# A change to a kernel

A Trainium2 kernel in raw Bass for eight cores. Each change is traced through the code before it is run; then its result is given, and at the end why.

## The inputs

From the reference program:

~~~python
kernel_name = 'mk_flamingo_gated_d1_seqx_r8_2c33f2'
~~~

The reference program's inputs, by name, type and shape, before any split over the cores:

~~~text
x: float32 [128, 64, 128]
ctx_1024: float32 [128, 64, 128]
mask_BxS2_ff1: float32 [128, 64]
g_xattn: float32 [1]
g_ffn: float32 [1]
L0_xattn_wq: float32 [128, 128]
L0_xattn_bq: float32 [128]
L0_xattn_wk: float32 [128, 128]
L0_xattn_bk: float32 [128]
L0_xattn_wv: float32 [128, 128]
L0_xattn_bv: float32 [128]
L0_ffn_gate_w: float32 [16, 128]
L0_ffn_expert_bias: float32 [16]
L0_ffn_w1: float32 [16, 128, 128]
L0_ffn_w2: float32 [16, 128, 128]
L0_ffn_w3: float32 [16, 128, 128]
L0_ffn_sw1: float32 [128, 128]
L0_ffn_sw2: float32 [128, 128]
L0_ffn_sw3: float32 [128, 128]
~~~

## The kernel

This version passes the check below. Parts that the changes do not touch are left out, as marked.

~~~python
from contextlib import ExitStack
import numpy as np
import concourse.bass as bass
from concourse import mybir
F32 = mybir.dt.float32
F32R = mybir.dt.float32r
F16 = mybir.dt.float16
U32 = mybir.dt.uint32
ALU = mybir.AluOpType
ACT = mybir.ActivationFunctionType
AX_X = mybir.AxisListType.X
CORES = 8
BATCH_ALL, SEQ, DIM = 128, 64, 128
HEADS, DH = 16, 8
EXPERTS, TOP_K = 16, 4
BATCH = BATCH_ALL // CORES
TOKENS = BATCH * SEQ
TILES = TOKENS // 128
QT = 256
QB, QTILES = QT // SEQ, QT // 128
QUARTERS = TOKENS // QT
PROJ = ((0, 1), (1, 2), (2, 4))
CHUNKS = ((0, 2), (2, 4))
GROUPS, GH = 4, 4
PAIRS = HEADS // 2
TERMS = 3
SROWS = TERMS * 32 + 2
KROWS = SROWS + 2
VCOLS = 2 * DH + 1
STEPS = EXPERTS + 1
RING = 4
GATE_GROUPS = ((0, 1), (1, 3), (3, 7), (7, 11), (11, EXPERTS))
WARM = 7
SHIFT = 16.0
SHIFT_PAIR = float(np.full(2, SHIFT, np.float16).view(np.float32)[0])
SCALE = float(1.0 / np.sqrt(DH))
EPS = 1e-5
NEVER = 1e30
PIECES = ((0, 3), (3, 8), (8, 13), (13, STEPS))
PACK_A = {"wk3": GROUPS * 96, "bk3": GROUPS, "ident": 128}
PACK_B = {"wq3": GROUPS * 96, "wv": DIM, "bq3": GROUPS, "head": GH, "tanh_in": 2, "bv": DIM, "ebias": EXPERTS,
          "ids": EXPERTS, "gateT": EXPERTS, "wq": DIM, "wk": DIM, "bq": 1, "bk": 1}
def attend(q, fill):
    def ahead(step, quarter, *batches):
        if quarter >= QUARTERS:
            return []
        return [(step, quarter * QB + b) for b in batches] if batches else [(step, quarter)]
    n = 2 * QTILES * q
    early = q > 0
    third = ahead("scores", q + 1, 2) + ahead("max", q + 1, 2)
    fourth = ahead("scores", q + 1, 3) + ahead("max", q + 1, 3)
    slots = [[("st", n), ("st", n + 1)],
             [("st", n + 2)] + ahead("scores", q + 1, 0, 1) if q == 1 else third + [("st", n + 2)],
             ([("st", n + 3)] + third + fourth if q == 1 else fourth + [("st", n + 3)]) + ahead("neg", q + 1) + [("pv", n)],
             ahead("maxT", q + 1) + (ahead("diag", q + 2) if early else []),
             [("pv", n + 1), ("norm", 2 * q)],
             [("pv", n + 2)] + (ahead("scores", q + 2, 0) if early else []),
             [("pv", n + 3)] + (ahead("scores", q + 2, 1) if early else ahead("diag", q + 2)) +
             ([("norm", 2 * q + 1)] if q + 1 < QUARTERS else []),
             ahead("max", q + 2, 0, 1)]
    if q == 0:
        slots[2:4] = [fourth + [("st", n + 3)] + ahead("neg", q + 1), ahead("maxT", q + 1) + [("pv", n)]]
    if q == CHUNKS[0][1]:
        slots[1:4] = [third + fourth + ahead("neg", q + 1), [("st", n + 2)] + ahead("maxT", q + 1) + [("st", n + 3)], [("pv", n)]]
        slots[5:] = []
    return [step for i, slot in enumerate(slots) for step in slot + fill.get(i, [])]
def schedule():
    s = [("ln1_stats", 0), ("ln1_scale", 0), ("k_fast", 0), ("xT", 0), ("ln1_stats", 1), ("q_fast", 0), ("diag", 0)]
    s += [("q_slow", 1), ("k_slow", 1), ("q_rest", 1), ("k_rest", 1), ("q_stack", 1), ("k_stack", 1), ("scores", 0)]
    s += [("scores", 1), ("w_high", 0), ("max", 0), ("max", 1), ("scores", 2), ("scores", 3)]
    s += [("w_high", 1), ("w_high", 2), ("k_slow", 2), ("max", 2), ("max", 3)]
    s += [("neg", 0), ("maxT", 0), ("w_rest", 0), ("ln1_scale", 1), ("k_rest", 2), ("small", 0), ("v", 0), ("v_sum", 0), ("xT", 1)]
    s += [("q_slow", 2), ("v_split", 0), ("diag", 1), ("q_rest", 2)]
    s += attend(0, {0: [("scores", 4), ("scores", 5), ("max", 4), ("max", 5)],
                    3: [("q_stack", 2), ("k_stack", 2), ("v", 1), ("v_sum", 1)], 5: [("v_split", 1)], 6: [("w2_load", 0), ("w_rest", 1)]})
    s += attend(1, {0: [("w_rest", 2)], 2: [("v", 2)], 3: [("v_sum", 2), ("w2_high", 0), ("v_split", 2), ("ln2_stats", 0), ("w2_high", 1),
                                       ("w2_high", 2)]})
    s += attend(2, {1: [("ln2_stats", 1), ("w2_rest", 0), ("w2_rest", 1), ("w2_rest", 2)],
                    2: [("ln2_scale", 0), ("ln2_scale", 1)],
                    3: [("x2T", 0), ("x2T", 1), ("x2_rest", 0), ("x2_rest", 1)]})
    s += attend(3, {0: [("logits", 0)] + [("router", 0, part) for part in range(6)], 1: [("pv", 10), ("pv", 11)],
                    2: [("w_high", 3), ("gexp", 0), ("silu_table", 0), ("up", 0, 0), ("router", 0, 6), ("router", 0, 7)],
                    3: [("norm", 5), ("up", 0, 1), ("gateT", 0)], 5: [("up", 1, 0)]})
    table = {(0, 0): [("w_rest", 3)], (0, 1): [("w2_high", 3), ("norm", TILES - 1), ("ln2_stats", 2)],
             (0, 2): [("ln2_scale", 2), ("ln2_stats", 3)], (0, 3): [("ln2_scale", 3), ("w2_rest", 3)],
             (0, 4): [("x2T", 2)], (0, 5): [("x2_rest", 2), ("x2T", 3)], (0, 6): [("x2_rest", 3)],
             (0, 8): [("logits", 1), ("router", 1, 0), ("router", 1, 1)], (0, 9): [("router", 1, 2), ("router", 1, 3)],
             (0, 10): [("router", 1, 4)], (0, 11): [("router", 1, 5)],
             (0, 12): [("gexp", 1), ("router", 1, 6), ("router", 1, 7)], (0, 15): [("gateT", 1)],
             (1, 4): [("y", 0)], (1, 6): [("out", 0)]}
    for c in range(len(CHUNKS)):
        for step in range(STEPS):
            s += table.get((c, step), []) + [("ffn", c, step)]
    return s + [("downs", 1), ("y", 1), ("out", 1)]
def after(eng, sem, count):
    if count > 0:
        eng.wait_ge(sem, count)
def build(nc, x, ctxT, mask, pack_a, pack_b, w1T, w2T, w3T, out):
    with ExitStack() as ctx:
        def sb(name, shape, dt=F32):
            return ctx.enter_context(nc.sbuf_tensor(name, shape, dt))
        def sem(name):
            return ctx.enter_context(nc.semaphore(name))
        def sems(name, n):
            return [sem(f"{name}{i}") for i in range(n)]
        x_t = x.rearrange("b s d -> (b s) d").rearrange("(t p) d -> p t d", p=128)
        out_t = out.rearrange("b s d -> (b s) d").rearrange("(t p) d -> p t d", p=128)
        mask_scr = nc.dram_tensor("mask_scr", [2, TOKENS], F16, kind="Internal").ap()
        q_scr, k_scr = (nc.dram_tensor(n, [128, 2, TOKENS], F16, kind="Internal").ap() for n in ("q_scr", "k_scr"))
        gate_scr = nc.dram_tensor("gate_scr", [EXPERTS, TOKENS], F32, kind="Internal").ap()
        pack_a_s, pack_b_s = sb("pack_a_s", list(pack_a.shape)), sb("pack_b_s", list(pack_b.shape))
        const = {}
        for pack, widths in ((pack_a_s, PACK_A), (pack_b_s, PACK_B)):
            at = 0
            for name, width in widths.items():
                const[name] = pack[:, at:at + width]
                at += width
        wk3, bk3, ident = (const[n] for n in PACK_A)
        wq3, wv, bq3, head, tanh_in, bv, ebias, ids, gateT, wq, wk, bq, bk = (const[n] for n in PACK_B)
        id16 = sb("id16", [128, 128], F16)
        tanh_s, bv_s = sb("tanh_s", [128, 2]), sb("bv_s", [128, DIM])
        mask_s = sb("mask_s", [BATCH, SEQ])
        mask_h, mask_l = sb("mask_h", [BATCH, SEQ], F16), sb("mask_l", [BATCH, SEQ], F16)
# ... lines 124 to 129 left out
        att, x2, out_s = x1, xn, x_s
# ... lines 131 to 133 left out
        ctx_s, xnT = sb("ctx_s", [128, TOKENS]), sb("xnT", [128, TOKENS])
        LATE = TOKENS - QT * PROJ[0][1]
# ... lines 136 to 149 left out
        lg, biased, chosen, masked, shifted, gexp, gate = (
            sb(n, [128, TILES, EXPERTS]) for n in ("lg", "biased", "chosen", "masked", "shifted", "gexp", "gate"))
        top8, top8_at = sb("top8", [128, TILES, 8]), sb("top8_at", [128, TILES, 8], U32)
        top_at = sb("top_at", [128, TILES, 8])
        hit = sb("hit", [128, TOP_K, TILES, EXPERTS])
        top, gsum, ginv = (sb(n, [128, TILES]) for n in ("top", "gsum", "ginv"))
        gateTr = xnT[0:EXPERTS, :]
        CH = QT * max(b - a for a, b in CHUNKS)
        gated_hid = prob[2:4]
        silu, hid = ([m[:, 2 * i:2 * i + 2, :].rearrange("p r n -> p (r n)").bitcast(F32) for i in range(2)]
                          for m in (probs_l, probs_h))
        u_h, u_l = ([sb(f"{n}{i}", [128, CH], F32R) for i in range(3)] for n in ("u_h", "u_l"))
        gate_b = sb("gate_b", [128, EXPERTS, CH])
        STAGED = 3 * STEPS * 128
        staged = gate_b.rearrange("p e t -> p (e t)")[:, EXPERTS * CH - STAGED:]
        w1_in, w3_in, w2_in = (staged[:, i * STEPS * 128:(i + 1) * STEPS * 128].rearrange("p (e i) -> p e i", i=128)
                               for i in range(3))
        yT = v_s.rearrange("p t d -> p (t d)")[:, 0:CH]
        bank = [ctx.enter_context(nc.psum_tensor(f"bank{i}", [128, 512], F32)) for i in range(8)]
        H1, H3, Y, O, W, M = (0, 1), (2, 4), (3, 5), 4, (5, 6), 7
        K_BANKS = (0, 1, 2, 3)
        Q_BANKS = (4, 5, 6, 0)
        KEY_BANKS = (None, 7, 4)
        V_BANKS = (3, 2, 2)
        X2_BANKS = (2, 7, 5, 6)
        OUT_BANKS = (6, 7)
        def out_bank(t):
            return Y[0] if t % 2 else O
        d_pack_a, d_pack_b, d_mask, d_mask_scr, d_mask_k = (
            sem(n) for n in ("d_pack_a", "d_pack_b", "d_mask", "d_mask_scr", "d_mask_k"))
        d_x, d_ctx, d_out = sems("d_x", len(CHUNKS)), sems("d_ctx", len(PROJ)), sem("d_out")
        d_w1, d_w3, d_w2 = sems("d_w1_", len(PIECES)), sems("d_w3_", len(PIECES)), sem("d_w2")
        d_q_scr, d_q, d_k_scr, d_k = sem("d_q_scr"), sem("d_q"), sem("d_k_scr"), sem("d_k")
        d_max, d_scr = sems("d_max", QUARTERS), sem("d_scr")
        d_gate = sems("d_gate", len(GATE_GROUPS))
        c_tanh, c_mask, c_id16, c_gate, c_bv = (
            sem(f"c_{n}") for n in ("tanh", "mask", "id16", "gate", "bv"))
        z_stack, z_v, z_ones = sem("z_stack"), sem("z_v"), sem("z_ones")
        w_hi, w_lo, w2_hi, w2_lo = (sem(n) for n in ("w_hi", "w_lo", "w2_hi", "w2_lo"))
        ln_stats, ln_mv, ln_ve, ln_rs, ln_neg, ln_shift, ln1_xn, ln2_x2 = (
# ... lines 190 to 192 left out
        k3_mm, k3_hi, k3_lo, q3_mm, q3_hi, q3_lo = (
            sem(n) for n in ("k3_mm", "k3_hi", "k3_lo", "q3_mm", "q3_hi", "q3_lo"))
        q_mm, q_hi, q_lo, k_mm, k_hi, k_lo = (sem(n) for n in ("q_mm", "q_hi", "q_lo", "k_mm", "k_hi", "k_lo"))
# ... lines 196 to 199 left out
            sem(f"a_{n}") for n in ("st_mm", "p_exp", "p_lo", "pv_mm", "o_inv", "o_norm", "x1_add"))
        x2_t, x2_hi, x2_lo, lg_mm, r_chain, r_exp, g_done, g_t, g_c = (
            sem(f"r_{n}") for n in ("x2_t", "x2_hi", "x2_lo", "lg_mm", "chain", "exp", "done", "g_t", "g_c"))
        h1_mm, h3_mm, f_silu, f_hid, f_gated, f_uh, f_ul, w2_mm = (
            sem(f"f_{n}") for n in ("h1_mm", "h3_mm", "silu", "hid", "gated", "uh", "ul", "w2_mm"))
        y_c, y_t, y_out = sem("t_y_c"), sem("t_y_t"), sem("t_y_out")
        STACK = TERMS * 16
        LAST = STEPS * len(CHUNKS) - 1
        ROUTER, ROUTER_EXP = 13, 11
        def tiles(part):
            return range(part[0] * QTILES, part[1] * QTILES)
        def tile_slice(part):
            return slice(part[0] * QTILES, part[1] * QTILES)
        def cols(part):
            return slice(part[0] * QT, part[1] * QT)
        def width(part):
            return QT * (part[1] - part[0])
        def late(part):
            return slice(cols(part).start - width(PROJ[0]), cols(part).stop - width(PROJ[0]))
        def proj_of(q):
            return next(i for i, (a, b) in enumerate(PROJ) if a <= q < b)
        def chunk_of(q):
            return next(i for i, (a, b) in enumerate(CHUNKS) if a <= q < b)
        def expert(f):
            c, s = divmod(f, STEPS)
            return s - 1 if c == 0 else (s + 1) % STEPS - 1
        def gated_ready(eng, f):
            if expert(f) < 0:
                eng.wait_ge(f_hid, f + 1)
            else:
                eng.wait_ge(f_gated, gated(f + 1))
        def probs_done(eng, f):
            if f < 2:
                eng.wait_ge(pv_mm, 2 * TILES - RING + 2 * f + 2)
                eng.wait_ge(p_lo, 2 * TILES - 1 + f)
        def gated(f):
            return sum(expert(i) >= 0 for i in range(f))
        def v_view(m, t, b):
            return m[64 * b:64 * b + 64, t, :, b * VCOLS:b * VCOLS + 2 * DH]
        def v_rows(t, b):
            return v_s[64 * b:64 * b + 64, t, :].rearrange("p t (a d) -> p t a d", a=PAIRS)
        def half_tiles(c, half):
            a = CHUNKS[c][0] * QTILES + half * QTILES
            return slice(a, a + QTILES)
        def diag_slot(q):
            return slice(q % 2 * QB, q % 2 * QB + QB)
        def stack_batches(q):
            return q_stack[0:SROWS, :, q * QT:(q + 1) * QT].rearrange("r g (b n) -> r b g n", n=SEQ)
        def spread_maxima(eng, q):
            eng.wait_ge(m_c, q + 1)
            eng.dma_start(
                q_diag[SROWS:KROWS, diag_slot(q), :, :, :].rearrange("h b g (a j) s -> h (b g a) (j s)", j=2),
                maxT_s[:, q, :]).then_inc(d_max[q], 16)
        block = ctx.enter_context(nc.Block())
        @block.sync
        def _(sp):
            def load_x(i):
                sp.dma_start(x_s[:, tile_slice(CHUNKS[i]), :], x_t[:, tile_slice(CHUNKS[i]), :]).then_inc(d_x[i], 16)
            def load_ctx(i):
                sp.dma_start(ctx_s[:, cols(PROJ[i])], ctxT[:, cols(PROJ[i])]).then_inc(d_ctx[i], 16)
            def load_weights(n):
                a, b = PIECES[n]
                for w_in, w, landed in ((w1_in, w1T, d_w1[n]), (w3_in, w3T, d_w3[n])):
                    sp.dma_start(w_in[:, a:b, :], w.rearrange("p (e i) -> p e i", i=128)[:, a:b, :]).then_inc(landed, 16)
# ... lines 264 to 280 left out
            for step, n, *more in schedule():
# ... lines 282 to 286 left out
                if step in ("q_stack", "k_stack"):
# ... lines 288 to 292 left out
                    for r, part in enumerate(terms):
                        sp.dma_start(stack[32 * r:32 * r + 32, :, at],
                                     scr[:, part, at].rearrange("(g p) n -> p g n", p=32)).then_inc(landed, 16)
                if step == "maxT" and n > 1:
                    spread_maxima(sp, n)
                if step == "w2_load":
                    sp.wait_ge(d_max[1], 16)
                    sp.dma_start(w2_in[:, :, :], w2T.rearrange("p (e i) -> p e i", i=128)).then_inc(d_w2, 16)
                if step == "gateT":
                    at = cols(CHUNKS[n])
                    sp.wait_ge(g_c, n + 1)
                    sp.dma_start(gate_scr[:, at], gateTr[:, at]).then_inc(d_scr, 16)
                    sp.wait_ge(d_scr, 16 * (n + 1))
                    for experts, landed in zip(GATE_GROUPS, d_gate):
                        group = slice(*experts)
                        if n == 0 and group.stop * CH > EXPERTS * CH - STAGED:
                            sp.wait_ge(w_lo, 2 * len(PIECES))
                            if group.stop * CH > EXPERTS * CH - STAGED // 3:
                                sp.wait_ge(w2_lo, len(PIECES))
                        if n > 0:
                            sp.wait_ge(f_gated, EXPERTS * (n - 1) + group.stop)
                        sp.dma_start(gate_b[:, group, :], gate_scr[group, at].partition_broadcast(128)).then_inc(landed, 16)
                if step == "out":
                    for half in range(2):
                        at = half_tiles(n, half)
                        sp.wait_ge(y_out, 2 * n + half + 1)
                        sp.dma_start(out_t[:, at, :], out_s[:, at, :]).then_inc(d_out, 16)
            sp.wait_ge(d_out, 2 * 16 * len(CHUNKS))
        @block.tensor
        def _(pe):
            frees = {}
            def take(i, semaphore, count):
                if i in frees:
                    pe.wait_ge(*frees[i])
                frees[i] = (semaphore, count)
                return bank[i]
            def down(f):
                c, s = divmod(f, STEPS)
                w = expert(f) + 1
                if s == 0:
                    take(Y[c], y_c, 2 * c + 2)
                if c == 0 and w in [a for a, _ in PIECES]:
                    pe.wait_ge(w2_lo, [a for a, _ in PIECES].index(w) + 1)
                pe.wait_ge(f_uh, f + 1)
                pe.matmul(bank[Y[c]][:, 0:CH], w2_h[:, w, :], u_h[f % 3][:, :], start=(s == 0), stop=False)
                pe.matmul(bank[Y[c]][:, 0:CH], w2_l[:, w, :], u_h[f % 3][:, :], start=False, stop=False)
                pe.wait_ge(f_ul, f + 1)
                pe.matmul(bank[Y[c]][:, 0:CH], w2_h[:, w, :], u_l[f % 3][:, :], start=False,
                          stop=(s == STEPS - 1)).then_inc(w2_mm, 1)
            taken = []
            def up(f, which):
                c, w = f // STEPS, expert(f) + 1
                at = cols(CHUNKS[c])
                if which == 0:
                    pe.wait_ge(x2_lo, CHUNKS[c][1])
                    if c == 0 and w in [a for a, _ in PIECES]:
                        pe.wait_ge(w_lo, 2 * [a for a, _ in PIECES].index(w) + 2)
                    dst, hi, lo, done = take(H1[f % 2], f_silu, f + 1), w1_h, w1_l, h1_mm
                else:
                    dst, hi, lo, done = take(H3[f % 2], f_hid, f + 1), w3_h, w3_l, h3_mm
                pe.matmul(dst[:, :], hi[:, w, :], x2_h[:, at], start=True, stop=False)
                pe.matmul(dst[:, :], lo[:, w, :], x2_h[:, at], start=False, stop=False)
                pe.matmul(dst[:, :], hi[:, w, :], x2_l[:, at], start=False, stop=True).then_inc(done, 1)
            pe.wait_ge(z_v, 1)
            for _ in range(WARM):
                pe.matmul(bank[M][:, :], v_l[:, 0, 0:4, :].rearrange("p a c -> p (a c)")[:, 0:128],
                          v_l.rearrange("p t a c -> p (t a c)")[:, 0:512], start=True, stop=True)
            for step, n, *more in schedule():
# ... lines 361 to 457 left out
                    last.then_inc(lg_mm, 1)
                if step == "gateT":
                    pe.wait_ge(g_done, n + 1)
                    dst = take(M, g_c, n + 1)
                    for i, t in enumerate(tiles(CHUNKS[n])):
                        last = pe.transpose(dst[0:EXPERTS, i * 128:(i + 1) * 128], gate[:, t, :], ident)
                    last.then_inc(g_t, 1)
                if step == "ffn":
                    s, = more
# ... lines 467 to 470 left out
                        down(f - 3)
                    if (f, 1) not in taken:
                        up(f, 1)
                if step == "up":
                    up(n, more[0])
                    taken.append((n, more[0]))
                if step == "downs":
                    for f in range(LAST - 3, LAST + 1):
                        down(f)
                if step == "out":
                    for half, i in enumerate(OUT_BANKS):
                        pe.wait_ge(y_c, 2 * n + half + 1)
                        dst = take(i, y_out, 2 * n + half + 1)
                        for j in range(QTILES):
                            t = half * QTILES + j
                            last = pe.transpose(dst[:, j * 128:(j + 1) * 128], yT[:, t * 128:(t + 1) * 128], ident)
                        last.then_inc(y_t, 1)
        @block.scalar
        def _(act):
# ... lines 490 to 493 left out
            def round_u(f):
                gated_ready(act, f)
                after(act, w2_mm, f - 2)
                act.activation(u_h[f % 3][:, :], gated_hid[f % 2][:, :], ACT.Copy).then_inc(f_uh, 1)
            for step, n, *more in schedule():
# ... lines 499 to 514 left out
                if step == "q_fast":
                    act.wait_ge(d_pack_b, 16)
                    for g in range(GROUPS):
                        act.wait_ge(q3_mm, g + 1)
                        act.activation(q_stack[0:96, g, cols(PROJ[0])], bank[Q_BANKS[g]][0:96, 0:width(PROJ[0])],
                                       ACT.Identity, bias=bq3[0:96, g:g + 1]).then_inc(q3_hi, 1)
                    act.activation(tanh_s[:, :], tanh_in, ACT.Tanh).then_inc(c_tanh, 1)
                if step == "w_high":
                    at = slice(*PIECES[n])
                    for w_in, hi, landed in ((w1_in, w1_h, d_w1[n]), (w3_in, w3_h, d_w3[n])):
                        act.wait_ge(landed, 16)
                        act.activation(hi[:, at, :], w_in[:, at, :], ACT.Copy).then_inc(w_hi, 1)
                if step == "w2_high":
                    at = slice(*PIECES[n])
# ... lines 529 to 554 left out
                if step == "x2T":
                    act.wait_ge(x2_t, n + 1)
                    act.activation(x2_h[:, n * QT:(n + 1) * QT], bank[X2_BANKS[n]][:, 0:QT], ACT.Copy).then_inc(x2_hi, 1)
                if step == "gexp":
                    at = tile_slice(CHUNKS[n])
                    act.wait_ge(r_chain, ROUTER * n + ROUTER_EXP)
                    act.activation(gexp[:, at, :], shifted[:, at, :], ACT.Silu if n else ACT.Exp).then_inc(r_exp, 1)
                if step == "gateT":
                    act.wait_ge(g_t, n + 1)
                    act.wait_ge(q3_lo, GROUPS)
                    act.wait_ge(q_mm, len(PROJ) - 1)
                    act.activation(gateTr[:, cols(CHUNKS[n])], bank[M][0:EXPERTS, 0:CH], ACT.Copy).then_inc(g_c, 1)
                if step == "ffn":
                    f = STEPS * n + more[0]
                    probs_done(act, f)
                    act.wait_ge(h1_mm, f + 1)
                    after(act, f_hid, f - 1)
                    act.activation(silu[f % 2][:, :], bank[H1[f % 2]][:, :], ACT.Silu).then_inc(f_silu, 1)
                    if f > 0:
                        round_u(f - 1)
# ... lines 575 to 587 left out
        def _(dve):
# ... lines 589 to 604 left out
            def normalise(part):
                dve.wait_ge(ln_rs, n_ln[0])
                for t in tiles(part):
                    last = dve.tensor_scalar(xn[:, t, :], x_s[:, t, :], mv[:, 0, t, 0:1], rs[:, 0, t:t + 1],
                                             ALU.subtract, ALU.mult)
                last.then_inc(ln1_xn, 1)
            n_chain = [0]
            def router(c, part):
                ts, nt = tile_slice(CHUNKS[c]), len(tiles(CHUNKS[c]))
                def link(ins):
                    ins.then_inc(r_chain, 1)
                    n_chain[0] += 1
                    dve.wait_ge(r_chain, n_chain[0])
                def over_tokens(a):
                    return a.unsqueeze(1).to_broadcast([128, nt, EXPERTS])
                def over_experts(a):
                    return a.unsqueeze(2).to_broadcast([128, nt, EXPERTS])
# ... lines 622 to 658 left out
                elif part == 7:
                    link(dve.tensor_reduce(gsum[:, ts], gexp[:, ts, :], AX_X, ALU.add))
                    link(dve.reciprocal(ginv[:, ts], gsum[:, ts]))
                    dve.tensor_tensor(gate[:, ts, :], gexp[:, ts, :], over_experts(ginv[:, ts]), ALU.mult).then_inc(g_done, 1)
            def rest_u(f):
                dve.wait_ge(f_uh, f + 1)
                dve.tensor_tensor(u_l[f % 3][:, :], gated_hid[f % 2][:, :], u_h[f % 3][:, :].bitcast(F32),
                                  ALU.subtract).then_inc(f_ul, 1)
            for step, n, *more in schedule():
                if step == "k_fast":
                    dve.wait_ge(d_mask, 16)
                    dve.tensor_scalar(mask_s[:, :], mask_s[:, :], -1.0, 10000.0 / SCALE / SHIFT, ALU.add,
                                      ALU.mult).then_inc(c_mask, 1)
                    dve.wait_ge(c_mask, 1)
                    dve.tensor_copy(mask_h[:, :], mask_s[:, :]).then_inc(c_mask, 1)
                    dve.wait_ge(c_mask, 2)
# ... lines 675 to 772 left out
                if step == "ffn":
                    s, = more
                    f = STEPS * n + s
                    probs_done(dve, f)
                    dve.wait_ge(h3_mm, f + 1)
                    dve.wait_ge(f_silu, f + 1)
                    if expert(f) < 0:
                        after(dve, f_ul, f - 1)
                        dst = gated_hid[f % 2]
                    else:
                        after(dve, f_gated, gated(f - 1))
                        dst = hid[f % 2]
                    dve.tensor_tensor(dst[:, :], silu[f % 2][:, :], bank[H3[f % 2]][:, :], ALU.mult).then_inc(f_hid, 1)
                    if f > 0:
                        rest_u(f - 1)
                if step == "downs":
                    rest_u(LAST)
                if step == "out":
                    for half, i in enumerate(OUT_BANKS):
                        at = half_tiles(n, half)
                        dve.wait_ge(y_t, 2 * n + half + 1)
                        dve.tensor_tensor(out_s[:, at, :], bank[i][:, 0:QT].rearrange("p (t d) -> p t d", d=DIM),
                                          x1[:, at, :], ALU.add).then_inc(y_out, 1)
        @block.gpsimd
        def _(pool):
            for m in (v_l, v_h):
                pool.memset(m.rearrange("p t a c -> p (t a c)").bitcast(F32), 0.0).then_inc(z_v, 1)
            pool.memset(mhalf[:, :], -0.5).then_inc(z_half, 1)
            pool.wait_ge(z_half, 1)
            for i, m in enumerate((q_stack, k_stack)):
                pool.memset(m[TERMS * 32:KROWS, :, :].rearrange("r g t -> r (g t)").bitcast(F32),
                            SHIFT_PAIR).then_inc(z_stack, 1)
                pool.wait_ge(z_stack, i + 1)
            n_ln = [0]
            def inverse_deviation(which, part):
                ts = tile_slice(part)
                n_ln[0] += 1
                pool.wait_ge(ln_ve, n_ln[0])
                pool.tensor_tensor(rs[:, which, ts], ve[:, which, ts], mhalf[:, 0:len(tiles(part))],
                                   ALU.pow).then_inc(ln_rs, 1)
            for step, n, *more in schedule():
                if step == "ln1_stats":
                    inverse_deviation(0, CHUNKS[n])
                if step == "ln2_stats":
                    inverse_deviation(1, (n, n + 1))
                    ts = tile_slice((n, n + 1))
                    pool.wait_ge(ln_rs, n_ln[0])
                    pool.wait_ge(ln_neg, n + 1)
                    pool.tensor_tensor(shift[:, ts], neg_mean[:, ts], rs[:, 1, ts], ALU.mult).then_inc(ln_shift, 1)
                if step == "xT" and n == 0:
                    pool.wait_ge(d_pack_a, 16)
                    pool.tensor_copy(id16[:, :], ident).then_inc(c_id16, 1)
                if step == "v_split":
                    at = tile_slice(PROJ[n])
                    pool.wait_ge(v_hi, n + 1)
                    for b in range(2):
                        pool.tensor_tensor(v_view(v_l, at, b), v_rows(at, b), v_view(v_h, at, b),
                                           ALU.subtract).then_inc(v_lo, 1)
                        pool.wait_ge(v_lo, 2 * n + b + 1)
                if step == "w_rest":
                    at = slice(*PIECES[n])
                    for i, (w_in, hi, lo) in enumerate(((w1_in, w1_h, w1_l), (w3_in, w3_h, w3_l))):
                        pool.wait_ge(w_hi, 2 * n + i + 1)
                        pool.tensor_tensor(lo[:, at, :], w_in[:, at, :], hi[:, at, :].bitcast(F32),
                                           ALU.subtract).then_inc(w_lo, 1)
                if step == "st":
                    pool.wait_ge(p_exp, n + 1)
                    after(pool, pv_mm, n + 1 - RING)
                    pool.tensor_tensor(prob_l[n % RING][:, :], prob[n % RING][:, :], prob_h[n % RING][:, :],
                                       ALU.subtract).then_inc(p_lo, 1)
                if step == "norm":
                    pool.wait_ge(o_norm, n + 1)
                    pool.tensor_tensor(x1[:, n, :], x_s[:, n, :], att[:, n, :], ALU.add).then_inc(x1_add, 1)
                if step == "ffn" and expert(STEPS * n + more[0]) >= 0:
                    f = STEPS * n + more[0]
                    e = expert(f)
                    for experts, landed in zip(GATE_GROUPS, d_gate):
                        if e == experts[0]:
                            pool.wait_ge(landed, 16 * (n + 1))
                    probs_done(pool, f)
                    pool.wait_ge(f_hid, f + 1)
                    after(pool, f_ul, f - 1)
                    pool.tensor_tensor(gated_hid[f % 2][:, :], hid[f % 2][:, :], gate_b[:, e, :], ALU.mult).then_inc(f_gated, 1)
def kernel(x, ctx_1024, mask_BxS2_ff1, g_xattn, g_ffn, L0_xattn_wq, L0_xattn_bq, L0_xattn_wk, L0_xattn_bk,
           L0_xattn_wv, L0_xattn_bv, L0_ffn_gate_w, L0_ffn_expert_bias, L0_ffn_w1, L0_ffn_w2, L0_ffn_w3,
           L0_ffn_sw1, L0_ffn_sw2, L0_ffn_sw3):
    import concourse.bacc as bacc
    from concourse.bass_utils import run_bass_kernel_spmd
    def turned(w, shared_w):
        w = np.concatenate([np.asarray(shared_w)[None], np.asarray(w)], 0)
        return w.transpose(2, 0, 1).reshape(w.shape[2], -1)
    def threefold(a):
        a = np.asarray(a).reshape(-1, GROUPS, 1, 32)
        return np.broadcast_to(a, (a.shape[0], GROUPS, TERMS, 32)).reshape(a.shape[0], -1)
    def spread(a):
        a = np.asarray(a).reshape(1, -1)
        return np.broadcast_to(a, (128, a.shape[1]))
    def padded(a):
        return np.concatenate([a, np.zeros((128 - a.shape[0], a.shape[1]), np.float32)], 0)
    rows = np.arange(SROWS)
    head_rows = np.where(rows[:, None] < 32 * TERMS, rows[:, None] % 32 // DH == np.arange(GH), True)
    parts = {
        "ident": np.eye(128, dtype=np.float32),
        "wk3": threefold(np.asarray(L0_xattn_wk).T), "wq3": threefold(np.asarray(L0_xattn_wq).T),
        "bk3": padded(threefold(np.asarray(L0_xattn_bk)[None]).reshape(GROUPS, -1).T),
        "bq3": padded(threefold(np.asarray(L0_xattn_bq)[None]).reshape(GROUPS, -1).T),
        "wq": np.asarray(L0_xattn_wq).T, "wk": np.asarray(L0_xattn_wk).T, "wv": np.asarray(L0_xattn_wv).T,
        "bq": np.asarray(L0_xattn_bq).reshape(DIM, 1), "bk": np.asarray(L0_xattn_bk).reshape(DIM, 1),
        "bv": spread(L0_xattn_bv), "ebias": spread(L0_ffn_expert_bias),
        "tanh_in": np.concatenate([spread(g_xattn), spread(g_ffn)], 1),
        "head": padded(head_rows.astype(np.float32)), "ids": spread(np.arange(EXPERTS, dtype=np.float32)),
        "gateT": np.asarray(L0_ffn_gate_w).T,
    }
    shared = {
        "pack_a": np.concatenate([parts[n] for n in PACK_A], 1),
        "pack_b": np.concatenate([parts[n] for n in PACK_B], 1),
        "w1T": turned(L0_ffn_w1, L0_ffn_sw1), "w2T": turned(L0_ffn_w2, L0_ffn_sw2),
        "w3T": turned(L0_ffn_w3, L0_ffn_sw3),
    }
    x, ctx_1024, mask = (np.asarray(a) for a in (x, ctx_1024, mask_BxS2_ff1))
    feeds = []
    for c in range(CORES):
        mine = slice(c * BATCH, (c + 1) * BATCH)
        own = {"x": x[mine], "ctxT": ctx_1024[mine].reshape(TOKENS, DIM).T, "mask": mask[mine]}
        feeds.append({name: np.ascontiguousarray(a) for name, a in {**own, **shared}.items()})
    nc = bacc.Bacc("TRN2", target_bir_lowering=False, num_devices=1)
    args = {name: nc.dram_tensor(f"in_{name}", a.shape, mybir.dt.from_np(a.dtype), kind="ExternalInput").ap()
            for name, a in feeds[0].items()}
    out = nc.dram_tensor("out_dram", (BATCH, SEQ, DIM), F32, kind="ExternalOutput").ap()
    build(nc, out=out, **args)
    arrays = [{f"in_{name}": a for name, a in f.items()} for f in feeds]
    r = run_bass_kernel_spmd(nc, arrays, core_ids=list(range(CORES)))
    return np.concatenate([r.results[c]["out_dram"] for c in range(CORES)], axis=0)
~~~

## The check

Each version is built for the chip and then run in the instruction-level simulator with its race detector on. The run must end, and the outputs must be finite and agree with the reference within bounds. A version can fail by a data race, a semaphore race, a deadlock, NaN or inf, wrong values, a read of memory that it has not written, or a refusal by the build. The simulator fills memory that was never written with NaN and refuses most reads of bytes that still belong to an earlier tile. The race detector takes semaphore waits and drains, with what follows from them, as order. Queue order serves between TensorE's matmuls and transposes, except in the row-tile case below; on another engine it does not order a compute instruction's write after an earlier compute instruction's read, whatever the distance. It also counts as data races, when nothing orders them, two engines on one PSUM bank and 32-partition quadrant, reads included; two matmuls from different row tiles of one tiling mode into one bank and quadrant; and two Pool instructions in which different Q7 cores both read or both write the same 16 partitions, the cores being counted from each operand's start partition. A wait on an engine's compute instruction covers its earlier compute instructions. Most reads of SBUF or PSUM bytes last written under another tensor's name are refused, padding included.

## Change 1, to the kernel above

~~~diff
--- before.py
+++ after.py
@@ -5,6 +5,7 @@
 F32 = mybir.dt.float32
 F32R = mybir.dt.float32r
 F16 = mybir.dt.float16
+BF16 = mybir.dt.bfloat16
 U32 = mybir.dt.uint32
 ALU = mybir.AluOpType
 ACT = mybir.ActivationFunctionType
@@ -29,7 +30,7 @@
 VCOLS = 2 * DH + 1
 STEPS = EXPERTS + 1
 RING = 4
-GATE_GROUPS = ((0, 1), (1, 3), (3, 7), (7, 11), (11, EXPERTS))
+GROWS = 3 * EXPERTS
 WARM = 7
 SHIFT = 16.0
 SHIFT_PAIR = float(np.full(2, SHIFT, np.float16).view(np.float32)[0])
@@ -39,7 +40,7 @@
 PIECES = ((0, 3), (3, 8), (8, 13), (13, STEPS))
 PACK_A = {"wk3": GROUPS * 96, "bk3": GROUPS, "ident": 128}
 PACK_B = {"wq3": GROUPS * 96, "wv": DIM, "bq3": GROUPS, "head": GH, "tanh_in": 2, "bv": DIM, "ebias": EXPERTS,
-          "ids": EXPERTS, "gateT": EXPERTS, "wq": DIM, "wk": DIM, "bq": 1, "bk": 1}
+          "ids": EXPERTS, "pick": EXPERTS, "gateT": EXPERTS, "wq": DIM, "wk": DIM, "bq": 1, "bk": 1}
 def attend(q, fill):
     def ahead(step, quarter, *batches):
         if quarter >= QUARTERS:
@@ -107,7 +108,6 @@
         out_t = out.rearrange("b s d -> (b s) d").rearrange("(t p) d -> p t d", p=128)
         mask_scr = nc.dram_tensor("mask_scr", [2, TOKENS], F16, kind="Internal").ap()
         q_scr, k_scr = (nc.dram_tensor(n, [128, 2, TOKENS], F16, kind="Internal").ap() for n in ("q_scr", "k_scr"))
-        gate_scr = nc.dram_tensor("gate_scr", [EXPERTS, TOKENS], F32, kind="Internal").ap()
         pack_a_s, pack_b_s = sb("pack_a_s", list(pack_a.shape)), sb("pack_b_s", list(pack_b.shape))
         const = {}
         for pack, widths in ((pack_a_s, PACK_A), (pack_b_s, PACK_B)):
@@ -116,8 +116,8 @@
                 const[name] = pack[:, at:at + width]
                 at += width
         wk3, bk3, ident = (const[n] for n in PACK_A)
-        wq3, wv, bq3, head, tanh_in, bv, ebias, ids, gateT, wq, wk, bq, bk = (const[n] for n in PACK_B)
-        id16 = sb("id16", [128, 128], F16)
+        wq3, wv, bq3, head, tanh_in, bv, ebias, ids, pick, gateT, wq, wk, bq, bk = (const[n] for n in PACK_B)
+        id16, idb = sb("id16", [128, 128], F16), sb("idb", [128, 128], BF16)
         tanh_s, bv_s = sb("tanh_s", [128, 2]), sb("bv_s", [128, DIM])
         mask_s = sb("mask_s", [BATCH, SEQ])
         mask_h, mask_l = sb("mask_h", [BATCH, SEQ], F16), sb("mask_l", [BATCH, SEQ], F16)
@@ -153,17 +153,15 @@
         top_at = sb("top_at", [128, TILES, 8])
         hit = sb("hit", [128, TOP_K, TILES, EXPERTS])
         top, gsum, ginv = (sb(n, [128, TILES]) for n in ("top", "gsum", "ginv"))
-        gateTr = xnT[0:EXPERTS, :]
+        gate3 = sb("gate3", [128, TILES, 3, EXPERTS], BF16)
+        gate3T = sb("gate3T", [GROWS, TOKENS], BF16)
+        rows_of = sb("rows_of", [GROWS, EXPERTS, 128], BF16)
         CH = QT * max(b - a for a, b in CHUNKS)
         gated_hid = prob[2:4]
         silu, hid = ([m[:, 2 * i:2 * i + 2, :].rearrange("p r n -> p (r n)").bitcast(F32) for i in range(2)]
                           for m in (probs_l, probs_h))
         u_h, u_l = ([sb(f"{n}{i}", [128, CH], F32R) for i in range(3)] for n in ("u_h", "u_l"))
-        gate_b = sb("gate_b", [128, EXPERTS, CH])
-        STAGED = 3 * STEPS * 128
-        staged = gate_b.rearrange("p e t -> p (e t)")[:, EXPERTS * CH - STAGED:]
-        w1_in, w3_in, w2_in = (staged[:, i * STEPS * 128:(i + 1) * STEPS * 128].rearrange("p (e i) -> p e i", i=128)
-                               for i in range(3))
+        w1_in, w3_in, w2_in = (sb(n, [128, STEPS, 128]) for n in ("w1_in", "w3_in", "w2_in"))
         yT = v_s.rearrange("p t d -> p (t d)")[:, 0:CH]
         bank = [ctx.enter_context(nc.psum_tensor(f"bank{i}", [128, 512], F32)) for i in range(8)]
         H1, H3, Y, O, W, M = (0, 1), (2, 4), (3, 5), 4, (5, 6), 7
@@ -171,8 +169,9 @@
         Q_BANKS = (4, 5, 6, 0)
         KEY_BANKS = (None, 7, 4)
         V_BANKS = (3, 2, 2)
-        X2_BANKS = (2, 7, 5, 6)
-        OUT_BANKS = (6, 7)
+        X2_BANKS = (2, 7, 7, 7)
+        G_BANKS, FREE_Y = ((6, 5), (6, 3)), 9
+        OUT_BANKS = ((3, 7), (7, 0))
         def out_bank(t):
             return Y[0] if t % 2 else O
         d_pack_a, d_pack_b, d_mask, d_mask_scr, d_mask_k = (
@@ -180,10 +179,9 @@
         d_x, d_ctx, d_out = sems("d_x", len(CHUNKS)), sems("d_ctx", len(PROJ)), sem("d_out")
         d_w1, d_w3, d_w2 = sems("d_w1_", len(PIECES)), sems("d_w3_", len(PIECES)), sem("d_w2")
         d_q_scr, d_q, d_k_scr, d_k = sem("d_q_scr"), sem("d_q"), sem("d_k_scr"), sem("d_k")
-        d_max, d_scr = sems("d_max", QUARTERS), sem("d_scr")
-        d_gate = sems("d_gate", len(GATE_GROUPS))
-        c_tanh, c_mask, c_id16, c_gate, c_bv = (
-            sem(f"c_{n}") for n in ("tanh", "mask", "id16", "gate", "bv"))
+        d_max = sems("d_max", QUARTERS)
+        c_tanh, c_mask, c_id16, c_idb, c_rows, c_gate, c_bv = (
+            sem(f"c_{n}") for n in ("tanh", "mask", "id16", "idb", "rows", "gate", "bv"))
         z_stack, z_v, z_ones = sem("z_stack"), sem("z_v"), sem("z_ones")
         w_hi, w_lo, w2_hi, w2_lo = (sem(n) for n in ("w_hi", "w_lo", "w2_hi", "w2_lo"))
         ln_stats, ln_mv, ln_ve, ln_rs, ln_neg, ln_shift, ln1_xn, ln2_x2 = (
@@ -200,12 +198,12 @@
             sem(f"a_{n}") for n in ("st_mm", "p_exp", "p_lo", "pv_mm", "o_inv", "o_norm", "x1_add"))
         x2_t, x2_hi, x2_lo, lg_mm, r_chain, r_exp, g_done, g_t, g_c = (
             sem(f"r_{n}") for n in ("x2_t", "x2_hi", "x2_lo", "lg_mm", "chain", "exp", "done", "g_t", "g_c"))
-        h1_mm, h3_mm, f_silu, f_hid, f_gated, f_uh, f_ul, w2_mm = (
-            sem(f"f_{n}") for n in ("h1_mm", "h3_mm", "silu", "hid", "gated", "uh", "ul", "w2_mm"))
+        h1_mm, h3_mm, g_mm, f_silu, f_hid, f_gated, f_uh, f_ul, w2_mm = (
+            sem(f"f_{n}") for n in ("h1_mm", "h3_mm", "g_mm", "silu", "hid", "gated", "uh", "ul", "w2_mm"))
         y_c, y_t, y_out = sem("t_y_c"), sem("t_y_t"), sem("t_y_out")
         STACK = TERMS * 16
         LAST = STEPS * len(CHUNKS) - 1
-        ROUTER, ROUTER_EXP = 13, 11
+        ROUTER, ROUTER_EXP = 17, 11
         def tiles(part):
             return range(part[0] * QTILES, part[1] * QTILES)
         def tile_slice(part):
@@ -232,6 +230,9 @@
             if f < 2:
                 eng.wait_ge(pv_mm, 2 * TILES - RING + 2 * f + 2)
                 eng.wait_ge(p_lo, 2 * TILES - 1 + f)
+        def gate_bank(f):
+            c, e = f // STEPS, expert(f)
+            return G_BANKS[c][e % 2 if c == 0 or e >= FREE_Y else 0]
         def gated(f):
             return sum(expert(i) >= 0 for i in range(f))
         def v_view(m, t, b):
@@ -298,20 +299,6 @@
                 if step == "w2_load":
                     sp.wait_ge(d_max[1], 16)
                     sp.dma_start(w2_in[:, :, :], w2T.rearrange("p (e i) -> p e i", i=128)).then_inc(d_w2, 16)
-                if step == "gateT":
-                    at = cols(CHUNKS[n])
-                    sp.wait_ge(g_c, n + 1)
-                    sp.dma_start(gate_scr[:, at], gateTr[:, at]).then_inc(d_scr, 16)
-                    sp.wait_ge(d_scr, 16 * (n + 1))
-                    for experts, landed in zip(GATE_GROUPS, d_gate):
-                        group = slice(*experts)
-                        if n == 0 and group.stop * CH > EXPERTS * CH - STAGED:
-                            sp.wait_ge(w_lo, 2 * len(PIECES))
-                            if group.stop * CH > EXPERTS * CH - STAGED // 3:
-                                sp.wait_ge(w2_lo, len(PIECES))
-                        if n > 0:
-                            sp.wait_ge(f_gated, EXPERTS * (n - 1) + group.stop)
-                        sp.dma_start(gate_b[:, group, :], gate_scr[group, at].partition_broadcast(128)).then_inc(landed, 16)
                 if step == "out":
                     for half in range(2):
                         at = half_tiles(n, half)
@@ -353,6 +340,14 @@
                 pe.matmul(dst[:, :], hi[:, w, :], x2_h[:, at], start=True, stop=False)
                 pe.matmul(dst[:, :], lo[:, w, :], x2_h[:, at], start=False, stop=False)
                 pe.matmul(dst[:, :], hi[:, w, :], x2_l[:, at], start=False, stop=True).then_inc(done, 1)
+            def gate_rows(f):
+                c, e = f // STEPS, expert(f)
+                if e < 0:
+                    return
+                pe.wait_ge(g_c, c + 1)
+                pe.wait_ge(c_rows, 1)
+                dst = take(gate_bank(f), f_gated, gated(f + 1))
+                pe.matmul(dst[:, :], rows_of[:, e, :], gate3T[:, cols(CHUNKS[c])], start=True, stop=True).then_inc(g_mm, 1)
             pe.wait_ge(z_v, 1)
             for _ in range(WARM):
                 pe.matmul(bank[M][:, :], v_l[:, 0, 0:4, :].rearrange("p a c -> p (a c)")[:, 0:128],
@@ -458,9 +453,11 @@
                     last.then_inc(lg_mm, 1)
                 if step == "gateT":
                     pe.wait_ge(g_done, n + 1)
+                    pe.wait_ge(c_idb, 1)
                     dst = take(M, g_c, n + 1)
                     for i, t in enumerate(tiles(CHUNKS[n])):
-                        last = pe.transpose(dst[0:EXPERTS, i * 128:(i + 1) * 128], gate[:, t, :], ident)
+                        last = pe.transpose(dst[0:GROWS, :].bitcast(BF16)[:, i * 128:(i + 1) * 128],
+                                            gate3[:, t, :, :].rearrange("p r e -> p (r e)"), idb[:, :])
                     last.then_inc(g_t, 1)
                 if step == "ffn":
                     s, = more
@@ -471,6 +468,7 @@
                         down(f - 3)
                     if (f, 1) not in taken:
                         up(f, 1)
+                    gate_rows(f)
                 if step == "up":
                     up(n, more[0])
                     taken.append((n, more[0]))
@@ -478,7 +476,7 @@
                     for f in range(LAST - 3, LAST + 1):
                         down(f)
                 if step == "out":
-                    for half, i in enumerate(OUT_BANKS):
+                    for half, i in enumerate(OUT_BANKS[n]):
                         pe.wait_ge(y_c, 2 * n + half + 1)
                         dst = take(i, y_out, 2 * n + half + 1)
                         for j in range(QTILES):
@@ -519,6 +517,8 @@
                         act.activation(q_stack[0:96, g, cols(PROJ[0])], bank[Q_BANKS[g]][0:96, 0:width(PROJ[0])],
                                        ACT.Identity, bias=bq3[0:96, g:g + 1]).then_inc(q3_hi, 1)
                     act.activation(tanh_s[:, :], tanh_in, ACT.Tanh).then_inc(c_tanh, 1)
+                    act.activation(rows_of[:, :, :], pick[0:GROWS, :].unsqueeze(2).to_broadcast([GROWS, EXPERTS, 128]),
+                                   ACT.Copy).then_inc(c_rows, 1)
                 if step == "w_high":
                     at = slice(*PIECES[n])
                     for w_in, hi, landed in ((w1_in, w1_h, d_w1[n]), (w3_in, w3_h, d_w3[n])):
@@ -561,9 +561,8 @@
                     act.activation(gexp[:, at, :], shifted[:, at, :], ACT.Silu if n else ACT.Exp).then_inc(r_exp, 1)
                 if step == "gateT":
                     act.wait_ge(g_t, n + 1)
-                    act.wait_ge(q3_lo, GROUPS)
-                    act.wait_ge(q_mm, len(PROJ) - 1)
-                    act.activation(gateTr[:, cols(CHUNKS[n])], bank[M][0:EXPERTS, 0:CH], ACT.Copy).then_inc(g_c, 1)
+                    act.activation(gate3T[:, cols(CHUNKS[n])], bank[M][0:GROWS, :].bitcast(BF16)[:, 0:CH],
+                                   ACT.Copy).then_inc(g_c, 1)
                 if step == "ffn":
                     f = STEPS * n + more[0]
                     probs_done(act, f)
@@ -659,11 +658,14 @@
                 elif part == 7:
                     link(dve.tensor_reduce(gsum[:, ts], gexp[:, ts, :], AX_X, ALU.add))
                     link(dve.reciprocal(ginv[:, ts], gsum[:, ts]))
-                    dve.tensor_tensor(gate[:, ts, :], gexp[:, ts, :], over_experts(ginv[:, ts]), ALU.mult).then_inc(g_done, 1)
-            def rest_u(f):
-                dve.wait_ge(f_uh, f + 1)
-                dve.tensor_tensor(u_l[f % 3][:, :], gated_hid[f % 2][:, :], u_h[f % 3][:, :].bitcast(F32),
-                                  ALU.subtract).then_inc(f_ul, 1)
+                    link(dve.tensor_tensor(gate[:, ts, :], gexp[:, ts, :], over_experts(ginv[:, ts]), ALU.mult))
+                    for r in range(2):
+                        link(dve.tensor_copy(gate3[:, ts, r, :], gate[:, ts, :]))
+                        left = dve.tensor_tensor(gate[:, ts, :] if r == 0 else gate3[:, ts, 2, :],
+                                                 gate[:, ts, :], gate3[:, ts, r, :], ALU.subtract)
+                        if r == 0:
+                            link(left)
+                    left.then_inc(g_done, 1)
             for step, n, *more in schedule():
                 if step == "k_fast":
                     dve.wait_ge(d_mask, 16)
@@ -778,17 +780,18 @@
                     dve.wait_ge(f_silu, f + 1)
                     if expert(f) < 0:
                         after(dve, f_ul, f - 1)
-                        dst = gated_hid[f % 2]
+                        dve.tensor_tensor(gated_hid[f % 2][:, :], silu[f % 2][:, :], bank[H3[f % 2]][:, :],
+                                          ALU.mult).then_inc(f_hid, 1)
                     else:
-                        after(dve, f_gated, gated(f - 1))
-                        dst = hid[f % 2]
-                    dve.tensor_tensor(dst[:, :], silu[f % 2][:, :], bank[H3[f % 2]][:, :], ALU.mult).then_inc(f_hid, 1)
-                    if f > 0:
-                        rest_u(f - 1)
-                if step == "downs":
-                    rest_u(LAST)
+                        dve.tensor_tensor(hid[f % 2][:, :], silu[f % 2][:, :], bank[H3[f % 2]][:, :],
+                                          ALU.mult).then_inc(f_hid, 1)
+                        dve.wait_ge(f_hid, f + 1)
+                        dve.wait_ge(g_mm, gated(f + 1))
+                        after(dve, f_ul, f - 1)
+                        dve.tensor_tensor(gated_hid[f % 2][:, :], hid[f % 2][:, :], bank[gate_bank(f)][:, :],
+                                          ALU.mult).then_inc(f_gated, 1)
                 if step == "out":
-                    for half, i in enumerate(OUT_BANKS):
+                    for half, i in enumerate(OUT_BANKS[n]):
                         at = half_tiles(n, half)
                         dve.wait_ge(y_t, 2 * n + half + 1)
                         dve.tensor_tensor(out_s[:, at, :], bank[i][:, 0:QT].rearrange("p (t d) -> p t d", d=DIM),
@@ -810,6 +813,11 @@
                 pool.wait_ge(ln_ve, n_ln[0])
                 pool.tensor_tensor(rs[:, which, ts], ve[:, which, ts], mhalf[:, 0:len(tiles(part))],
                                    ALU.pow).then_inc(ln_rs, 1)
+            def rest_u(f):
+                pool.wait_ge(f_uh, f + 1)
+                after(pool, w2_mm, f - 2)
+                pool.tensor_tensor(u_l[f % 3][:, :], gated_hid[f % 2][:, :], u_h[f % 3][:, :].bitcast(F32),
+                                   ALU.subtract).then_inc(f_ul, 1)
             for step, n, *more in schedule():
                 if step == "ln1_stats":
                     inverse_deviation(0, CHUNKS[n])
@@ -822,6 +830,7 @@
                 if step == "xT" and n == 0:
                     pool.wait_ge(d_pack_a, 16)
                     pool.tensor_copy(id16[:, :], ident).then_inc(c_id16, 1)
+                    pool.tensor_copy(idb[:, :], ident).then_inc(c_idb, 1)
                 if step == "v_split":
                     at = tile_slice(PROJ[n])
                     pool.wait_ge(v_hi, n + 1)
@@ -843,16 +852,10 @@
                 if step == "norm":
                     pool.wait_ge(o_norm, n + 1)
                     pool.tensor_tensor(x1[:, n, :], x_s[:, n, :], att[:, n, :], ALU.add).then_inc(x1_add, 1)
-                if step == "ffn" and expert(STEPS * n + more[0]) >= 0:
-                    f = STEPS * n + more[0]
-                    e = expert(f)
-                    for experts, landed in zip(GATE_GROUPS, d_gate):
-                        if e == experts[0]:
-                            pool.wait_ge(landed, 16 * (n + 1))
-                    probs_done(pool, f)
-                    pool.wait_ge(f_hid, f + 1)
-                    after(pool, f_ul, f - 1)
-                    pool.tensor_tensor(gated_hid[f % 2][:, :], hid[f % 2][:, :], gate_b[:, e, :], ALU.mult).then_inc(f_gated, 1)
+                if step == "ffn" and STEPS * n + more[0] > 0:
+                    rest_u(STEPS * n + more[0] - 1)
+                if step == "downs":
+                    rest_u(LAST)
 def kernel(x, ctx_1024, mask_BxS2_ff1, g_xattn, g_ffn, L0_xattn_wq, L0_xattn_bq, L0_xattn_wk, L0_xattn_bk,
            L0_xattn_wv, L0_xattn_bv, L0_ffn_gate_w, L0_ffn_expert_bias, L0_ffn_w1, L0_ffn_w2, L0_ffn_w3,
            L0_ffn_sw1, L0_ffn_sw2, L0_ffn_sw3):
@@ -881,6 +884,7 @@
         "bv": spread(L0_xattn_bv), "ebias": spread(L0_ffn_expert_bias),
         "tanh_in": np.concatenate([spread(g_xattn), spread(g_ffn)], 1),
         "head": padded(head_rows.astype(np.float32)), "ids": spread(np.arange(EXPERTS, dtype=np.float32)),
+        "pick": padded((np.arange(GROWS)[:, None] % EXPERTS == np.arange(EXPERTS)).astype(np.float32)),
         "gateT": np.asarray(L0_ffn_gate_w).T,
     }
     shared = {
~~~

### Trace

**Step 1. Hunks in order.**
- Constants: `BF16` and `GROWS = 48` come in; `GATE_GROUPS` goes; `pick` (16 columns) joins `PACK_B`.
- DRAM `gate_scr` goes; `idb` is added.
- `gateTr` (a view of `xnT`) and `gate_b` go. `gate3`, `gate3T`, `rows_of` come, and `w1_in/w3_in/w2_in` become tensors of their own.
- `X2_BANKS` becomes (2,7,7,7); `G_BANKS`, `FREE_Y` are new; `OUT_BANKS` becomes per chunk.
- Semaphores: `d_scr` and `d_gate` go; `c_idb`, `c_rows`, `g_mm` come. `ROUTER` goes from 13 to 17.
- SP: the gate round trip through DRAM goes.
- PE: `gate_rows`, bf16 gate transposes, new out banks.
- ACT: fills `rows_of`; `gateT` copies into `gate3T` with two waits fewer.
- DVE: the gate is split in three; the gating multiply arrives from Pool; `rest_u` leaves.
- Pool: `idb` copy, `rest_u` in, gating out. Host: `pick`.

**Step 2. Space and names.** Out goes `gate_b`, 16·512·4 = 32768 bytes per partition. In come 3·17·128·4 = 26112, `gate3` 768, `gate3T` 2048, `rows_of` 4096, `idb` 256 and `pick` 64, which is 33344. The growth is 576 bytes; the total cannot be formed. The old waits on `w_lo` and `w2_lo` before gate loads protected the staging overlap, which no longer exists. The waits on `q3_lo` and `q_mm` protected `xnT`, which `gateT` no longer writes. Those removals close.

**Step 3. Router count.** Part 7 had two links, 12 and 13. It now links the gate product (14), the copy r=0 (15), the subtraction r=0 (16) and the copy r=1 (17). The final subtraction carries `g_done` instead. So 17 is right; chunk 1's `gexp` waits 17+11 = 28. Every read of `gate` or `gate3` by DVE after a write follows a wait inside `link`, including the in-place subtraction. Router 0's parts all precede router 1's in the schedule. The middle router parts are left out; their link count is untouched.

**Step 4. Transposes and layout.** `gate3[:, t, :, :]` is [128, 48] bf16 and `idb` bf16, written by Pool after `d_pack_a` and covered by `c_idb`. The output is `dst[0:48, :].bitcast(BF16)`, 1024 wide, tiles at 0, 128, 256, 384. The Trainium skill's PSUM page warns that a 2-byte transpose writes pairs as 4-byte words; runs of 128 at even starts place each element correctly, and such a transpose overwrites. ACT reads 512 bf16 values, legal for a PSUM read, into SBUF `gate3T`. Row index is r·16+e. `pick[k, e]` is 1 where k % 16 = e, so rows e, 16+e and 32+e are summed. All 48 rows of both matmul operands are written: `rows_of` through `c_rows`, `gate3T` through `g_c`. Three bf16 terms carry about 24 bits and multiply by 1.0 into fp32, so the gate value survives.

**Step 5. Gate banks, first trips.** f=0 is the shared expert and returns. f=1, e=0: bank 6, freed at `f_gated` 1. f=2, e=1: bank 5, freed at 2. f=3 takes bank 6 after `f_gated` ≥ 1. Does anything else hold 5 or 6? `X2_BANKS` has left both, and attention's `W` banks precede in PE order; their `take` lines are left out. Chunk 0's accumulator is bank 3, so no overlap.

**Step 6. Chunk change.** f=16, e=15 uses bank 5, freed at `f_gated` 16. `down(17)` takes `Y[1]` = 5 and waits for that. f=17, e=0 uses bank 6, last used by f=15. For e = 0 to 8 all use bank 6, each waiting for its predecessor. At e=9 bank 3 enters. Its history is Y[0] freed at `y_c` 2, then `out` 0 at (1,6) taking it until `y_out` 1; e=9 comes at (1,9) and waits on that. Last: e=15 uses bank 3, while `out` 1 uses 7 (after `y_out` 2) and 0 (after its last `f_silu`). No bank is shared unordered.

**Step 7. Bank 7 reuse for x2T.** `gateT` 0 leaves `frees[7] = (g_c, 1)`. x2T 2 at (0,4) follows it, and x2T 3 at (0,5) should wait for the release of x2T 2; that `take` is left out. Could that hang? DVE reaches `x2_rest` 2 after its ffn 4, whose needs (up 4, gate rows 4, silu 4) PE and ACT issue before x2T 3. No cycle. `logits` 1 comes at (0,8), after both.

**Step 8. `hid` rewritten without its wait.** `after(dve, f_gated, gated(f - 1))` is gone, and queue order on DVE does not order a write after an earlier read. Writer f must follow the multiply f-2, which reads `hid[f % 2]`. DVE waits `f_silu` ≥ f+1. ACT's silu f comes after its step f-1, which ran `round_u(f - 2)`, and `gated_ready` there waited `f_gated` ≥ gated(f-1). That includes multiply f-2. For f=3: ACT step 2 runs `round_u(1)`, waiting `f_gated` 1, before silu 3. For f=33 the target is `gated_hid`. The transitive wait closes it.

**Step 9. `gated_hid`.** DVE writes f after `f_ul` ≥ f-1, so Pool's `rest_u(f-2)` has read it. Pool had waited `f_uh` ≥ f-1, so ACT's read ended too. The first two writes have `probs_done`: f=0 needs `p_lo` 15, covering n=14 in `prob[2]`; f=1 needs 16, covering `prob[3]`. The read of `hid` follows `f_hid` ≥ f+1, and the bank read follows `g_mm`. Only one input is PSUM. Closed.

**Step 10. `u_h` and `u_l`.** Pool writes `u_l[f % 3]` after `w2_mm` ≥ f-2, meaning down f-3 is done. ACT rewrites `u_h[f % 3]` for f+3 after `w2_mm` ≥ f+1; down f had waited `f_ul` ≥ f+1, so Pool's read is over. Pool's operands are SBUF, all on the same 128 partitions.

**Step 11. Cycles.** DVE step f needs Pool's `rest_u(f-2)`, issued at Pool's step f-1; that needs ACT's `round_u(f-2)`, also at step f-1, which needs multiply f-2. Pool's `norm` 7 and `ln2_stats` work at (0,1) and (0,2) waits on DVE and attention steps placed earlier. Bank 6 in chunk 1 makes PE step f wait on DVE f-1, whose PE inputs came in step f-1. At the end, `downs` has Pool's `rest_u(33)`, and ACT's matching `round_u` lies in the left-out lines. No loop shows.

**Step 12. Remaining operands.** ACT's broadcast of `pick[0:48]` reads SBUF after `d_pack_b`. The unpacking order matches `PACK_B`, and the host concatenates by name. The K=48 matmul starts at partition 0, and every earlier matmul in its bank is behind a `take` wait, so no two row tiles meet.

**Step 13. Weighing.** The riskiest access is the rewrite of `hid` after its explicit wait was removed; the `f_silu` wait through ACT's `round_u(f - 2)` closes it. Bank 3's three uses are closed by `frees`. The remaining doubt is the unprinted PE `take` lines and the 576 bytes. The forecast is a pass.

Verdict before the run: it passes the check (chance of passing: 86 in 100).

### Result

The version passed the check.

## Why change 1 passed

A near version failed with a data race:

~~~text
PsumBankConflict: PSUM bank conflict (core 0): DVE READ(bank7) and the earlier PE WRITE(bank7) both use PSUM bank 7, partitions 0-31, and nothing orders them: the earlier instruction is PE instruction #679 and engine DVE is only synchronized with PE instructions through #677.
Prior Instruction I-1217 :  PE Matmult out=[dt.float32@bank7_set+384:[[512, 128], [1, 128]]] in=[dt.float32@pack_a_s_set+388:[[516, 128], [1, 128]], dt.float32@v_s_set+384:[[1024, 128], [1, 128]]] start_tensor_calc=True stop_tensor_calc=True is_transpose=True tile_size=(128, 128) tile_position=(0, 0)  update:S[t_y_t]++1
[cut]
~~~

From that version to this one:

~~~diff
--- before.py
+++ after.py
@@ -171,6 +171,6 @@
         V_BANKS = (3, 2, 2)
         X2_BANKS = (2, 7, 7, 7)
-        G_BANKS, FREE_Y = ((6, 5), (6, 3)), 6
-        OUT_BANKS = ((7, 7), (0, 1))
+        G_BANKS, FREE_Y = ((6, 5), (6, 3)), 9
+        OUT_BANKS = ((3, 7), (7, 0))
         def out_bank(t):
             return Y[0] if t % 2 else O
@@ -479,9 +479,8 @@
                     for half, i in enumerate(OUT_BANKS[n]):
                         pe.wait_ge(y_c, 2 * n + half + 1)
-                        if half == 0 or i != OUT_BANKS[n][0]:
-                            take(i, y_out, 2 * n + 2)
+                        dst = take(i, y_out, 2 * n + half + 1)
                         for j in range(QTILES):
                             t = half * QTILES + j
-                            last = pe.transpose(bank[i][:, t * 128:(t + 1) * 128], yT[:, t * 128:(t + 1) * 128], ident)
+                            last = pe.transpose(dst[:, j * 128:(j + 1) * 128], yT[:, t * 128:(t + 1) * 128], ident)
                         last.then_inc(y_t, 1)
         @block.scalar
@@ -796,5 +795,5 @@
                         at = half_tiles(n, half)
                         dve.wait_ge(y_t, 2 * n + half + 1)
-                        dve.tensor_tensor(out_s[:, at, :], bank[i][:, half * QT:(half + 1) * QT].rearrange("p (t d) -> p t d", d=DIM),
+                        dve.tensor_tensor(out_s[:, at, :], bank[i][:, 0:QT].rearrange("p (t d) -> p t d", d=DIM),
                                           x1[:, at, :], ALU.add).then_inc(y_out, 1)
         @block.gpsimd
~~~

The easiest place to break is `out` for chunk 0, where PE transposes two halves while DVE drains the first. The near version had `OUT_BANKS = ((7, 7), (0, 1))` and called `take` only `if half == 0 or i != OUT_BANKS[n][0]`, so half 1 went into bank 7 with no wait on `y_out`.

The message fits. PE #679 writes `bank7_set+384` from `v_s_set+384`, which is t=3, in half 1. DVE is ordered only through #677, likely half 0's last transpose (t=1), since its read waits `y_t` ≥ 1. The columns differ, 0:256 against 384:512, but the check and the Trainium skill's PSUM page both count bank and quadrant, not address.

Here `((3, 7), (7, 0))` gives each half its own bank, and `dst = take(i, y_out, 2 * n + half + 1)` is unconditional. Chunk 1's half 0 reuses bank 7 only after `y_out` 2. Either the separate banks or the unconditional `take` would remove this conflict, the first by parting the pair and the second by ordering it (not run apart).

Bank 3 now also carries `out`, taken at (1, 6). With `FREE_Y` 9 its next use is e=9 at (1, 9), which waits `y_out` ≥ 1 through `frees`. The original kernel was protected by `OUT_BANKS = (6, 7)`.

On a chip. No chip run of this version is shown, and a pass in the simulator leaves that open.

The trace in hindsight. The forecast was right. Step 6 decided it by following bank 3, and bank 7 into `out` 1, through `frees`. It did not spell out that chunk 0's half 1 goes to bank 7 while DVE reads bank 3, the pair that failed in the near version; step 13 ranked `hid` as riskiest instead.

Step 11 is false in "Bank 6 in chunk 1 makes PE step f wait on DVE f-1": that holds for f=18 to 25 (e=1 to 8). f=17 waits on f=15, and f=27 (e=10) waits on f=25.

Steps 5, 7, 11 and 12 leaned on left-out lines: PE's earlier `take` calls, x2T's `take`, and ACT's last `round_u`. The pass settles those doubts and the 576-byte growth for the simulator and build.

To carry over. When a change reassigns PSUM banks to output halves, check for each pair of successive halves that the PE write either goes to another bank or quadrant or is ordered against the reader of the earlier half; disjoint columns of one bank and quadrant do not help.
